# Earlier start of the expert down-projection matmuls, and a new order of the vector engine's end-of-step work

A Trainium2 kernel in raw Bass, reviewed for correctness before it was run.

## The reference

~~~python
import numpy as np
import jax
import jax.numpy as jnp
def _softmax(x, axis=-1):
    return jax.nn.softmax(x, axis=axis)
def _gelu(x):
    return jax.nn.gelu(x, approximate=True)
def _silu(x):
    return jax.nn.silu(x)
def _sigmoid(x):
    return jax.nn.sigmoid(x)
def _layernorm(x, axis=-1, eps=1e-05):
    m = jnp.mean(x, axis=axis, keepdims=True)
    v = jnp.var(x, axis=axis, keepdims=True)
    return (x - m) / jnp.sqrt(v + eps)
def _scatter_add(tgt, idx, src, axis=0):
    return tgt.at[idx].add(src)
def _segment_sum(src, seg, n):
    return jax.ops.segment_sum(src, seg, n)
kernel_name = 'mk_vit_tower_d1_tok_img768_r4_505d01'
def setup_inputs(seed: int=0):
    np.random.seed(seed)
    _w = jnp.asarray
    def _rec_inputs():
        import jax
        import jax.numpy as jnp
        _rk = jax.random.key(seed)
        x = 7.57192e-06 + 1.00007 * jax.random.normal(jax.random.fold_in(_rk, 1), (32, 3, 96, 96), jnp.float32)
        return x
    x = _rec_inputs()
    def _L0_tok_setup():
        import jax, jax.numpy as jnp
        import numpy as np
        K = 4
        STRIDE = 4
        EPS = 1e-05
        SLOPE = 0.01
        def conv2d(x, w, b, stride):
            out = jax.lax.conv_general_dilated(x, w, (stride, stride), 'VALID', dimension_numbers=('NCHW', 'OIHW', 'NCHW'))
            return out + b[None, :, None, None]
        def batchnorm(x, g, b, m, v):
            inv = g / jnp.sqrt(v + EPS)
            return x * inv[None, :, None, None] + (b - m * inv)[None, :, None, None]
        def leaky_relu(x):
            return jnp.where(x >= 0, x, SLOPE * x)
        def deform_conv(x, offset, w, b):
            B, C, H, W = x.shape
            Ho, Wo = (offset.shape[2], offset.shape[3])
            KK = K * K
            off = offset.reshape(B, KK, 2, Ho, Wo)
            kh = jnp.repeat(jnp.arange(K), K).astype(x.dtype)
            kw = jnp.tile(jnp.arange(K), K).astype(x.dtype)
            base_y = (jnp.arange(Ho) * STRIDE).astype(x.dtype)
            base_x = (jnp.arange(Wo) * STRIDE).astype(x.dtype)
            py = base_y[None, None, :, None] + kh[None, :, None, None] + off[:, :, 0]
            px = base_x[None, None, None, :] + kw[None, :, None, None] + off[:, :, 1]
            y0 = jnp.floor(py)
            x0 = jnp.floor(px)
            wy = py - y0
            wx = px - x0
            def corner(yc, xc):
                yi = yc.astype(jnp.int32)
                xi = xc.astype(jnp.int32)
                valid = (yi >= 0) & (yi < H) & (xi >= 0) & (xi < W)
                yi = jnp.clip(yi, 0, H - 1)
                xi = jnp.clip(xi, 0, W - 1)
                v = jax.vmap(lambda img, a, c: img[:, a, c])(x, yi, xi)
                return v * valid[:, None].astype(x.dtype)
            v00 = corner(y0, x0)
            v01 = corner(y0, x0 + 1)
            v10 = corner(y0 + 1, x0)
            v11 = corner(y0 + 1, x0 + 1)
            wy_ = wy[:, None]
            wx_ = wx[:, None]
            sampled = v00 * (1 - wy_) * (1 - wx_) + v01 * (1 - wy_) * wx_ + v10 * wy_ * (1 - wx_) + v11 * wy_ * wx_
            out = jnp.einsum('bckhw,ock->bohw', sampled, w.reshape(w.shape[0], C, KK))
            return out + b[None, :, None, None]
        key = jax.random.key(seed)
        ks = jax.random.split(key, 16)
        f32 = jnp.float32
        inp = {'x': jax.random.normal(ks[0], (64, 3, 224, 224), f32), 'stem_w': jax.random.normal(ks[1], (96, 3, 4, 4), f32) * 0.1, 'stem_b': jax.random.normal(ks[2], (96,), f32) * 0.05, 'bn1_g': jax.random.uniform(ks[3], (96,), f32, 0.5, 1.5), 'bn1_b': jax.random.normal(ks[4], (96,), f32) * 0.05, 'bn1_m': jax.random.normal(ks[5], (96,), f32) * 0.05, 'bn1_v': jax.random.uniform(ks[6], (96,), f32, 0.5, 1.5), 'off_w': jax.random.normal(ks[7], (32, 96, 4, 4), f32) * 0.02, 'off_b': jax.random.normal(ks[8], (32,), f32) * 0.02, 'dcn_w': jax.random.normal(ks[9], (192, 96, 4, 4), f32) * 0.05, 'dcn_b': jax.random.normal(ks[10], (192,), f32) * 0.05, 'bn2_g': jax.random.uniform(ks[11], (192,), f32, 0.5, 1.5), 'bn2_b': jax.random.normal(ks[12], (192,), f32) * 0.05, 'bn2_m': jax.random.normal(ks[13], (192,), f32) * 0.05, 'bn2_v': jax.random.uniform(ks[14], (192,), f32, 0.5, 1.5)}
        return inp
    _L0_tok_all = _L0_tok_setup()
    _L0_tok_in = {k: v for k, v in _L0_tok_all.items() if k in ('stem_w', 'stem_b', 'bn1_g', 'bn1_b', 'bn1_m', 'bn1_v', 'off_w', 'off_b', 'dcn_w', 'dcn_b', 'bn2_g', 'bn2_b', 'bn2_m', 'bn2_v')}
    del _L0_tok_all
    def _L0_attn_setup():
        import jax, jax.numpy as jnp
        import numpy as np
        import math
        B, N, C = (8, 1024, 192)
        H = 12
        DH = C // H
        M = 64
        LN_EPS = 1e-05
        def _phi(t, random_features):
            norm_sq = 0.5 * jnp.sum(t * t, axis=-1, keepdims=True)
            proj = jnp.einsum('bhnd,md->bhnm', t, random_features)
            return jnp.exp(proj - norm_sq) * (1.0 / math.sqrt(M))
        key = jax.random.key(seed)
        ks = jax.random.split(key, 7)
        x = jax.random.normal(ks[0], (B, N, C), dtype=jnp.float32)
        W_qkv = jax.random.normal(ks[1], (C, 3 * C), dtype=jnp.float32) * (1.0 / math.sqrt(C))
        W_proj = jax.random.normal(ks[2], (C, C), dtype=jnp.float32) * (1.0 / math.sqrt(C))
        b_proj = jnp.zeros((C,), dtype=jnp.float32)
        gamma = jnp.ones((C,), dtype=jnp.float32)
        beta = jnp.zeros((C,), dtype=jnp.float32)
        random_features = jax.random.normal(ks[3], (M, DH), dtype=jnp.float32) / math.sqrt(DH)
        return {'x': x, 'W_qkv': W_qkv, 'W_proj': W_proj, 'b_proj': b_proj, 'gamma': gamma, 'beta': beta, 'random_features': random_features}
    _L0_attn_all = _L0_attn_setup()
    _L0_attn_in = {k: v for k, v in _L0_attn_all.items() if k in ('W_qkv', 'W_proj', 'b_proj', 'gamma', 'beta', 'random_features')}
    del _L0_attn_all
    def _L0_ffn_setup():
        import jax, jax.numpy as jnp
        import numpy as np
        B, T, H, F, E = (128, 32, 192, 768, 3)
        key = jax.random.key(seed)
        ks = jax.random.split(key, 4)
        s = 0.02
        return {'x': jax.random.normal(ks[0], (B, T, H), jnp.float32), 'Wg': jax.random.normal(ks[1], (E, H), jnp.float32) * s, 'W1': jax.random.normal(ks[2], (E, H, F), jnp.float32) * s, 'b1': jnp.zeros((E, F), jnp.float32), 'W2': jax.random.normal(ks[3], (E, F, H), jnp.float32) * s, 'b2': jnp.zeros((E, H), jnp.float32)}
    _L0_ffn_all = _L0_ffn_setup()
    _L0_ffn_in = {k: v for k, v in _L0_ffn_all.items() if k in ('Wg', 'W1', 'b1', 'W2', 'b2')}
    del _L0_ffn_all
    return {'x': x, 'L0_tok_stem_w': _L0_tok_in['stem_w'], 'L0_tok_stem_b': _L0_tok_in['stem_b'], 'L0_tok_bn1_g': _L0_tok_in['bn1_g'], 'L0_tok_bn1_b': _L0_tok_in['bn1_b'], 'L0_tok_bn1_m': _L0_tok_in['bn1_m'], 'L0_tok_bn1_v': _L0_tok_in['bn1_v'], 'L0_tok_off_w': _L0_tok_in['off_w'], 'L0_tok_off_b': _L0_tok_in['off_b'], 'L0_tok_dcn_w': _L0_tok_in['dcn_w'], 'L0_tok_dcn_b': _L0_tok_in['dcn_b'], 'L0_tok_bn2_g': _L0_tok_in['bn2_g'], 'L0_tok_bn2_b': _L0_tok_in['bn2_b'], 'L0_tok_bn2_m': _L0_tok_in['bn2_m'], 'L0_tok_bn2_v': _L0_tok_in['bn2_v'], 'L0_attn_W_qkv': _L0_attn_in['W_qkv'], 'L0_attn_W_proj': _L0_attn_in['W_proj'], 'L0_attn_b_proj': _L0_attn_in['b_proj'], 'L0_attn_gamma': _L0_attn_in['gamma'], 'L0_attn_beta': _L0_attn_in['beta'], 'L0_attn_random_features': _L0_attn_in['random_features'], 'L0_ffn_Wg': _L0_ffn_in['Wg'], 'L0_ffn_W1': _L0_ffn_in['W1'], 'L0_ffn_b1': _L0_ffn_in['b1'], 'L0_ffn_W2': _L0_ffn_in['W2'], 'L0_ffn_b2': _L0_ffn_in['b2']}
def reference(x, L0_tok_stem_w, L0_tok_stem_b, L0_tok_bn1_g, L0_tok_bn1_b, L0_tok_bn1_m, L0_tok_bn1_v, L0_tok_off_w, L0_tok_off_b, L0_tok_dcn_w, L0_tok_dcn_b, L0_tok_bn2_g, L0_tok_bn2_b, L0_tok_bn2_m, L0_tok_bn2_v, L0_attn_W_qkv, L0_attn_W_proj, L0_attn_b_proj, L0_attn_gamma, L0_attn_beta, L0_attn_random_features, L0_ffn_Wg, L0_ffn_W1, L0_ffn_b1, L0_ffn_W2, L0_ffn_b2):
    import jax
    import jax.numpy as jnp
    def _L0_tok_ref(x, stem_w, stem_b, bn1_g, bn1_b, bn1_m, bn1_v, off_w, off_b, dcn_w, dcn_b, bn2_g, bn2_b, bn2_m, bn2_v):
        import jax, jax.numpy as jnp
        import numpy as np
        K = 4
        STRIDE = 4
        EPS = 1e-05
        SLOPE = 0.01
        def conv2d(x, w, b, stride):
            out = jax.lax.conv_general_dilated(x, w, (stride, stride), 'VALID', dimension_numbers=('NCHW', 'OIHW', 'NCHW'))
            return out + b[None, :, None, None]
        def batchnorm(x, g, b, m, v):
            inv = g / jnp.sqrt(v + EPS)
            return x * inv[None, :, None, None] + (b - m * inv)[None, :, None, None]
        def leaky_relu(x):
            return jnp.where(x >= 0, x, SLOPE * x)
        def deform_conv(x, offset, w, b):
            B, C, H, W = x.shape
            Ho, Wo = (offset.shape[2], offset.shape[3])
            KK = K * K
            off = offset.reshape(B, KK, 2, Ho, Wo)
            kh = jnp.repeat(jnp.arange(K), K).astype(x.dtype)
            kw = jnp.tile(jnp.arange(K), K).astype(x.dtype)
            base_y = (jnp.arange(Ho) * STRIDE).astype(x.dtype)
            base_x = (jnp.arange(Wo) * STRIDE).astype(x.dtype)
            py = base_y[None, None, :, None] + kh[None, :, None, None] + off[:, :, 0]
            px = base_x[None, None, None, :] + kw[None, :, None, None] + off[:, :, 1]
            y0 = jnp.floor(py)
            x0 = jnp.floor(px)
            wy = py - y0
            wx = px - x0
            def corner(yc, xc):
                yi = yc.astype(jnp.int32)
                xi = xc.astype(jnp.int32)
                valid = (yi >= 0) & (yi < H) & (xi >= 0) & (xi < W)
                yi = jnp.clip(yi, 0, H - 1)
                xi = jnp.clip(xi, 0, W - 1)
                v = jax.vmap(lambda img, a, c: img[:, a, c])(x, yi, xi)
                return v * valid[:, None].astype(x.dtype)
            v00 = corner(y0, x0)
            v01 = corner(y0, x0 + 1)
            v10 = corner(y0 + 1, x0)
            v11 = corner(y0 + 1, x0 + 1)
            wy_ = wy[:, None]
            wx_ = wx[:, None]
            sampled = v00 * (1 - wy_) * (1 - wx_) + v01 * (1 - wy_) * wx_ + v10 * wy_ * (1 - wx_) + v11 * wy_ * wx_
            out = jnp.einsum('bckhw,ock->bohw', sampled, w.reshape(w.shape[0], C, KK))
            return out + b[None, :, None, None]
        h = conv2d(x, stem_w, stem_b, 4)
        h = leaky_relu(batchnorm(h, bn1_g, bn1_b, bn1_m, bn1_v))
        offset = conv2d(h, off_w, off_b, 4)
        h = deform_conv(h, offset, dcn_w, dcn_b)
        h = leaky_relu(batchnorm(h, bn2_g, bn2_b, bn2_m, bn2_v))
        B, C, Ho, Wo = h.shape
        return h.reshape(B, C, Ho * Wo).transpose(0, 2, 1)
    def _L0_attn_ref(x, W_qkv, W_proj, b_proj, gamma, beta, random_features):
        import jax, jax.numpy as jnp
        import numpy as np
        import math
        B, N, C = (8, 1024, 192)
        H = 12
        DH = C // H
        M = 64
        LN_EPS = 1e-05
        def _phi(t, random_features):
            norm_sq = 0.5 * jnp.sum(t * t, axis=-1, keepdims=True)
            proj = jnp.einsum('bhnd,md->bhnm', t, random_features)
            return jnp.exp(proj - norm_sq) * (1.0 / math.sqrt(M))
        b, n, c = x.shape
        qkv = (x @ W_qkv).reshape(b, n, 3, H, DH)
        qkv = jnp.transpose(qkv, (2, 0, 3, 1, 4))
        q, k, v = (qkv[0], qkv[1], qkv[2])
        q_p = _phi(q, random_features)
        k_p = _phi(k, random_features)
        kv = jnp.einsum('bhnm,bhnd->bhmd', k_p, v)
        out = jnp.einsum('bhnm,bhmd->bhnd', q_p, kv)
        k_sum = jnp.sum(k_p, axis=2)
        normalizer = jnp.einsum('bhnm,bhm->bhn', q_p, k_sum)[..., None]
        out = out / (normalizer + 1e-06)
        x_attn = jnp.transpose(out, (0, 2, 1, 3)).reshape(b, n, c)
        x_attn = x_attn @ W_proj + b_proj
        y = x + x_attn
        mu = jnp.mean(y, axis=-1, keepdims=True)
        var = jnp.mean(jnp.square(y - mu), axis=-1, keepdims=True)
        return (y - mu) * jax.lax.rsqrt(var + LN_EPS) * gamma + beta
    def _L0_ffn_ref(x, Wg, W1, b1, W2, b2):
        import jax, jax.numpy as jnp
        import numpy as np
        B, T, H, F, E = (128, 32, 192, 768, 3)
        scores = jax.nn.softmax(jnp.mean(x, axis=1) @ Wg.T, axis=-1)
        _, idx = jax.lax.top_k(scores, 1)
        sel = idx[:, 0]
        h = jax.nn.gelu(jnp.einsum('bth,ehf->betf', x, W1) + b1[None, :, None, :], approximate=False)
        y = jnp.einsum('betf,efh->beth', h, W2) + b2[None, :, None, :]
        w = scores * jax.nn.one_hot(sel, E, dtype=scores.dtype)
        out = jnp.einsum('beth,be->bth', y, w)
        return out
    h = _L0_tok_ref(x, L0_tok_stem_w, L0_tok_stem_b, L0_tok_bn1_g, L0_tok_bn1_b, L0_tok_bn1_m, L0_tok_bn1_v, L0_tok_off_w, L0_tok_off_b, L0_tok_dcn_w, L0_tok_dcn_b, L0_tok_bn2_g, L0_tok_bn2_b, L0_tok_bn2_m, L0_tok_bn2_v)
    h = h + _L0_attn_ref(_layernorm(h, axis=-1), L0_attn_W_qkv, L0_attn_W_proj, L0_attn_b_proj, L0_attn_gamma, L0_attn_beta, L0_attn_random_features)
    h = h + _L0_ffn_ref(_layernorm(h, axis=-1), L0_ffn_Wg, L0_ffn_W1, L0_ffn_b1, L0_ffn_W2, L0_ffn_b2)
    return h
_drawn_inputs = setup_inputs
def setup_inputs(seed=0):
    import zlib
    import numpy as np
    out = dict(_drawn_inputs(seed))
    spreads = {'L0_attn_b_proj': (0.0, 0.1),
     'L0_attn_gamma': (1.0, 0.2),
     'L0_attn_beta': (0.0, 0.1),
     'L0_ffn_b1': (0.0, 0.8),
     'L0_ffn_b2': (0.0, 0.375)}
    factors = {'L0_attn_random_features': 3.378, 'L0_ffn_W1': 3.221, 'L0_ffn_W2': 2.885}
    for name, (base, spread) in spreads.items():
        noise = np.random.default_rng([zlib.crc32(name.encode()), seed]).standard_normal(out[name].shape)
        drawn = base * np.exp(spread * noise) if base else spread * noise
        out[name] = jnp.asarray(drawn.astype(out[name].dtype))
    for name, factor in factors.items():
        out[name] = (out[name] * factor).astype(out[name].dtype)
    return out
~~~

## The kernel before

This version passed the check below.

Parts that the change does not touch are left out, as marked.

~~~python
from contextlib import ExitStack
import numpy as np
import concourse.bass as bass
from concourse import mybir
F32 = mybir.dt.float32
I32 = mybir.dt.int32
ALU = mybir.AluOpType
ACT = mybir.ActivationFunctionType
AX = mybir.AxisListType
IMAGES, CIN, SIDE = 32, 3, 96
STRIDE = 4
C1, C2 = 96, 192
GRID = SIDE // STRIDE
OUT_SIDE = GRID // STRIDE
STEM_K = CIN * STRIDE * STRIDE
STEM_ROWS = 64 + STEM_K
TOK_IMG = OUT_SIDE * OUT_SIDE
TAPS = STRIDE * STRIDE
GROUP = 8
GROUPS = IMAGES // GROUP
SUB = GROUP // 2
ROWS = SUB * GRID
TOK = GROUP * TOK_IMG
SUBTOK = TOK // 2
COLS = TOK * TAPS // 128
FULL = TOK // 128
REST = TOK - 128 * FULL
BATCH = 4
BATCHES = COLS // BATCH
SLOTS = 6
CHUNKS = BATCH * C1 // 128
QUADS = TAPS // BATCH
CELL = 4 * C1
PIXEL = 2 * C1
PAD = GRID
HEADS, DH, M = 12, 16, 64
PAIRS = HEADS // 2
QK = 2 * C2 // 128
QUAD = 32
VW = DH + 1
EXPERTS, FF = 3, 768
FCH = FF // 128
TILES = ((0, 108), (108, 108), (216, 72))
TT = 108
ROWTILES = ((0, 128), (128, 128), (256, 32))
SPREAD = 128 * (FULL + 1)
ADDS = ((0, 0), (0, 1), (0, 2), (1, 2), (1, 1), (1, 0), (2, 2), (2, 0), (2, 1))
WIDE = 128
PART = C2 - WIDE
SLOPE = 0.01
EPS = 1e-5
# ... lines 52 to 56 left out
ROOT = root_factors()
def tables():
# ... lines 59 to 71 left out
    spread_tok = np.concatenate([np.arange(TOK), np.tile(np.arange(128 * FULL, TOK), QUADS - 1)])
# ... lines 73 to 83 left out
def build(nc, a, out):
    a = dict(a)
    w = {n.split("_", 2)[2] if n.startswith("L0_") else n: ap for n, ap in a.items()}
    cells = [nc.dram_tensor(f"cells{g}", (PAD + GROUP * GRID * GRID, PIXEL), F32, kind="Internal").ap() for g in range(GROUPS)]
    out_rows = out.rearrange("b t c -> (b t) c")
    with ExitStack() as ctx:
        def sb(name, shape, dt=F32):
            return ctx.enter_context(nc.sbuf_tensor(name, shape, dt))
        def sem(name):
            return ctx.enter_context(nc.semaphore(name))
# ... lines 94 to 112 left out
        w_up = sb("w_up", [128, EXPERTS, FF])
        w_up_rest = sb("w_up_rest", [128, EXPERTS, FCH // 2, 128])
        w_down = sb("w_down", [128, EXPERTS, FCH, C2])
        b_up = sb("b_up", [128, EXPERTS * FCH])
        b_down = sb("b_down", [128, EXPERTS, C2])
        gamma = sb("gamma_sb", [128, C2])
# ... lines 119 to 142 left out
        QP_END = 3 * HEADS * M + PAIRS * TOK
# ... lines 144 to 149 left out
        bn_nat, gate_nat = qk[0:15, 0, 0:96], qk[0:EXPERTS, 1, 0:C2]
        bup_nat = qk[0:EXPERTS * FCH, 2, 0:128]
        feat_nat = qk[0:M, 3, 0:8 * DH].rearrange("m (h d) -> m h d", h=8)
        mv = sb("mv", [TT, 3, 3, HEADS * VW])
# ... lines 154 to 173 left out
        gates = sb("gates", [128, 3, EXPERTS])
        hid = sb("hid", [128, 2, FCH, TOK])
        y = sb("y", [128, 3, C2])
        y_parts = sb("y_parts", [128, C2])
        flat = ring[:, :, :, :].rearrange("p s b c -> p (s b c)")
        HALF = GRID * C1
# ... lines 180 to 182 left out
        H_AT = 2 * CHUNKS * 128
# ... lines 184 to 191 left out
        banks = ctx.enter_context(nc.psum_tensor("bank", [128, 8, 512], F32))
# ... lines 193 to 229 left out
        gate_chain, logit_chain, logit_ready, prob_exp = sem("gate_chain"), sem("logit_chain"), sem("logit_ready"), sem("prob_exp")
        up_mm, gelu_done, down_mm, y_added = sem("up_mm"), sem("gelu_done"), sem("down_mm"), sem("y_added")
        y_biased, stored = sem("y_biased"), sem("stored")
        edges, edges_later, table_in = sem("edges"), sem("edges_later"), sem("table_in")
        pool_turns, dve_turns = sem("pool_turns"), sem("dve_turns")
        still = h3[:, :, :].rearrange("p t c -> p (t c)")[:, 0:512]
        IN_SBUF = 2
        THIRD_BANKS = (7, 4, 5, 6, 7, 5, 7, 4, 3, 2, 7, 4)
        RSQRT = 7
        MOMENTS = 7 + RSQRT
        EXPS, FEATS = 7, 5
# ... lines 241 to 249 left out
        EARLY = 3
        ROWS_ON_DVE = (range(1, 12, 2), (1, 3, 4), (8,), ())
        STORE_PARTS = (3, 3, 3, 1)
        NAT_GATE, NAT_UP, NAT_FEAT = 376, 392, 416
        HALF_CELLS = PAD + (SUB * GRID - 1) * GRID
        DOWN_PLACES = (((7, 0), (4, 0), (4, 256)), ((7, 256), (4, 0), (4, 256)), ((7, 0), (4, 0), (6, 0)))
# ... lines 256 to 297 left out
        def h_window(g, s, kh, kw):
# ... lines 299 to 302 left out
            if s == 0:
                return bass.AP(hid, at, [[2 * FCH * TOK, C1]] + steps)
            return bass.AP(shared, H_AT + at, [[TAPS * TOK, C1]] + steps)
        def bn_done(g, n):
# ... lines 307 to 328 left out
        def _(sp):
# ... lines 330 to 409 left out
            for dst, name in ((gamma, "gamma"), (beta, "beta"), (b_proj, "b_proj")):
                sp.dma_start(dst[:, :], w[name].partition_broadcast(128)).then_inc(ld_attn, 16)
            def step(g, has_last, has_next):
                if g == 0:
                    store_half(1, 1, STORE_PARTS[1])
# ... lines 415 to 427 left out
        def _(pool):
# ... lines 429 to 499 left out
            gather(0)
            def step(g, has_last, has_next):
                if g == 0:
                    pool.wait_ge(edges_later, 32 * (GROUPS - 1))
                if has_next:
                    gather(g + 1)
            steps(step)
        @block.tensor
        def _(pe):
# ... lines 509 to 598 left out
            def natural():
                pe.wait_ge(ld_nat, 16 * 3)
                pe.wait_ge(idx_chain, 1)
                for kt, (first, last) in enumerate(((0, WIDE), (WIDE, C2))):
                    pe.transpose(ps[4][0:last - first, NAT_GATE + 4 * kt:NAT_GATE + 4 * kt + 3], gate_nat[:, first:last], ident[0:3, 0:3])
                pe.transpose(ps[4][:, NAT_UP:NAT_UP + EXPERTS * FCH], bup_nat[:, :], ident[0:18, 0:18])
                pe.transpose(ps[4][:, NAT_FEAT:NAT_FEAT + 64], feat_nat[:, :, :].rearrange("m h d -> m (h d)"),
                             ident[0:64, 0:64]).then_inc(nat_mm, 1)
# ... lines 607 to 693 left out
            def dcn_first():
# ... lines 695 to 784 left out
                offset_half(2, 1)
            def dcn(g, has_last, has_next):
                for k in range(BATCHES):
                    dcn_turn(g, k)
# ... lines 789 to 811 left out
            def value_wide(t):
                t0, n = TILES[t]
                pe.matmul(ps[t][0:n, 0:C2], lnT[:, 0, t0:t0 + n], w_v[:, 0, :], start=True, stop=False)
            def value_rest(t, i):
                t0, n = TILES[t]
                pe.matmul(ps[t][0:n, 0:C2], lnT[lower(i), 1, t0:t0 + n], w_v[lower(i), 1, :],
                          start=False, stop=True).then_inc(v_mm, 1)
            def qkv(g, has_last, has_next):
                if has_last:
                    pe.wait_ge(gelu_done, 18 * (g - 1) + 12)
                    pe.wait_ge(y_added, 9 * (g - 1) + 1)
                if g == 0:
                    pe.wait_ge(bn_evac, bn_done(2, 12))
                    pe.wait_ge(xt_evac, 18)
                pe.wait_ge(t2_evac, 3 * g + 1)
                qk_wide(g, 2)
                qk_wide(g, 1)
                if g < 2:
                    pe.wait_ge(idx_chain, 11 * (g + 2) + 1)
                else:
                    pe.wait_ge(y_added, 9 * (g - 1) + 5)
                qk_wide(g, 0)
                pe.wait_ge(t2_evac, 3 * (g + 1))
                for t in (2, 0, 1):
                    value_wide(t)
                qk_rest(2, 0)
                qk_rest(1, 1)
                qk_rest(0, 0)
                value_rest(2, 1)
                value_rest(0, 0)
                value_rest(1, 1)
            def k_features(t, pairs, first):
                t0, n = TILES[t]
                for part in range(2):
                    for i, p in enumerate(pairs):
                        r, c = (6 + p) % 4, (6 + p) // 4
                        mm = pe.matmul(ps[first + i][0:n, 128 * t:128 * t + 128], qk[quad(r), QK * part + c, t0:t0 + n],
                                       w_feat[quad(r), part, :], start=(part == 0), stop=(part == 1), skip_group_check=True)
                return mm
            def q_features(pairs, first):
                for part in range(2):
                    for i, p in enumerate(pairs):
                        r = p % 4
                        mm = pe.matmul(ps[first + i][:, 0:TOK], w_feat[quad(r), part, :], qk[quad(r), QK * part + p // 4, :],
                                       start=(part == 0), stop=(part == 1))
                        if part == 1 and i % 2 == 1:
                            mm.then_inc(feat_mm, 1)
            def features(g):
                pe.wait_ge(q_copied, QK * (g + 1))
                pe.wait_ge(q_squared, QK * g + 1)
                for t in range(3):
                    mm = k_features(t, (2, 3, 4, 5), 4)
                mm.then_inc(feat_mm, 1)
                pe.wait_ge(q_squared, QK * g + 2)
                pe.wait_ge(v_evac, 3 * g + 1)
                for t in range(3):
                    mm = k_features(t, (0, 1), 2)
                mm.then_inc(feat_mm, 1)
                pe.wait_ge(q_squared, QK * g + 3)
                pe.wait_ge(exp_done, EXPS * g + 2)
                q_features((0, 1, 2, 3), 4)
                pe.wait_ge(exp_done, EXPS * g + 4)
                q_features((4, 5), 2)
            def kv_sums(g):
                pe.wait_ge(v_evac, 3 * (g + 1))
                for u in range(6):
                    t, b = u // 2, u % 2
                    n = TILES[t][1]
                    ni = n // TOK_IMG
                    if u == 2:
                        pe.wait_ge(exp_done, EXPS * g + 5)
                    if u >= 3:
                        pe.wait_ge(kv_lo, 6 * g + (u - 2))
                        pe.wait_ge(kv_hi, 6 * g + (u - 2))
                    for i in range(3):
                        p = 3 * b + i
                        mm = pe.matmul(kv_bank(u)[:, 102 * i:102 * i + 34 * ni], kp[0:n, t, 128 * p:128 * p + 128],
                                       mv[0:n, t, 0:ni, 34 * p:34 * p + 34], start=True, stop=True)
                    mm.then_inc(kv_mm, 1)
            def attend(g):
                pe.wait_ge(exp_done, EXPS * (g + 1))
                for u in range(6):
                    t, b = u // 2, u % 2
                    t0, n = TILES[t]
                    ni = n // TOK_IMG
                    pe.wait_ge(kv_lo, 6 * g + (u + 1))
                    pe.wait_ge(kv_hi, 6 * g + (u + 1))
                    if u >= 2:
                        pe.wait_ge(o_evac, 6 * g + (u - 1))
                    for i in range(3):
                        p = 3 * b + i
                        mm = pe.matmul(ps[2 + b][0:n, 102 * i:102 * i + 34 * ni], qp[:, p, t0:t0 + n],
                                       kv[:, t, p, 0:ni, :], start=True, stop=True)
                    mm.then_inc(out_mm, 1)
                    if g == 0 and b == 1:
                        stem_x(3, 0, t, t + 1)
            def project(g):
                pe.wait_ge(t3_evac, 3 * g + 1)
                for tiles in ((0, 1), (2,)):
                    if g == 0 and tiles == (2,):
                        pe.wait_ge(bn_evac, bn_done(3, 2))
                    for t in tiles:
                        t0, n = ROWTILES[t]
                        pe.matmul(ps[2 + t][0:n, 0:C2], lnT[:, 0, t0:t0 + n], w_proj[:, 0, :], start=True, stop=False)
                    pe.wait_ge(t3_evac, 3 * (g + 1))
                    for t in tiles:
                        t0, n = ROWTILES[t]
                        pe.matmul(ps[2 + t][0:n, 0:C2], lnT[lower(t % 2), 1, t0:t0 + n], w_proj[lower(t % 2), 1, :],
                                  start=False, stop=True).then_inc(proj_mm, 1)
            def logits(g):
                pe.wait_ge(rt_copied, g + 1)
                for kt, rows in enumerate((WIDE, PART)):
                    mm = pe.matmul(ps[3][0:GROUP, 0:EXPERTS], xbar[0:rows, kt, :], w_gate[0:rows, kt, :], start=(kt == 0), stop=(kt == 1))
                mm.then_inc(logit_mm, 1)
            def spread_gates(g):
                pe.wait_ge(chosen_ready, g + 1)
                for t in range(FULL + 1):
                    mm = pe.matmul(ps[4][:, 4 * t:4 * t + 3], spread[0:GROUP, 128 * t:128 * t + 128], chosen[:, :], start=True, stop=True)
                mm.then_inc(spread_mm, 1)
            def up_wide(g, e, q):
                for f in (2 * q, 2 * q + 1):
                    n = FCH * e + f
                    if n == 0:
                        pe.wait_ge(t4_evac, 3 * g + 1)
                    elif n == 1 and later(g):
                        pe.wait_ge(y_added, 9 * (g - 1) + 7)
                    elif up_free(g, n) > 0:
                        pe.wait_ge(gelu_done, 18 * g + up_free(g, n))
                    pe.matmul(up_bank(g, n)[:, 0:TOK], w_up[:, e, 128 * f:128 * f + 128], xfT[:, 0, :], start=True, stop=False)
            def up_rest(g, e, q):
                if e == 0 and q == 0:
                    pe.wait_ge(t4_evac, 3 * (g + 1))
                for i in range(2):
                    pe.matmul(up_bank(g, FCH * e + 2 * q + i)[:, 0:TOK], w_up_rest[lower(i), e, q, :], xfT[lower(i), 1, :],
                              start=False, stop=True).then_inc(up_mm, 1)
            def up(g, e, q):
                up_wide(g, e, q)
                up_rest(g, e, q)
            def down(g, e, t):
                t0, n = ROWTILES[t]
                pe.wait_ge(gelu_done, 18 * g + 6 * (e + 1))
                if e == 0 and t == 1:
                    pe.wait_ge(gates_ready, g + 1)
                if e == 0 and t == 0 and later(g):
                    pe.wait_ge(y_rest, g)
                elif e == 0 and t == 0:
                    pe.wait_ge(ld_down, 16 * 4)
                if e == 1:
                    pe.wait_ge(y_added, 9 * g + 3)
                if e == 2 and t == 1:
                    pe.wait_ge(y_added, 9 * g + 5)
                for f in range(FCH):
                    if t < FULL:
                        mm = pe.matmul(down_out(e, t), hid[:, e % 2, f, t0:t0 + n],
                                       w_down[:, e, f, :], start=(f == 0), stop=(f == FCH - 1))
                    else:
                        q = f % 4
                        mm = pe.matmul(down_out(e, t)[32 * q:32 * q + 32, :], hid[:, e % 2, f, t0:t0 + n],
                                       w_down[:, e, f, :], start=(f < 4), stop=(f + 4 >= FCH), skip_group_check=True)
                mm.then_inc(down_mm, 1)
            pe.wait_ge(still_zero, 1)
            still_products(3, 512)
            pe.wait_ge(ld_stem, 48)
            pe.wait_ge(zeroed, 2)
            pe.wait_ge(ld_bn, 16 * 10)
            pe.transpose(ps[5][0:96, 192:207], bn_nat[:, :], ident[0:15, 0:15])
            pe.transpose(ps[5][0:STEM_ROWS, 0:96], stem_nat[:, :], ident[0:96, 0:96]).then_inc(nat_mm, 1)
            still_products(2, 256)
            pe.wait_ge(xr_zeroed, 1)
            pe.wait_ge(nat_evac, 1)
            pe.wait_ge(bn_chain, 1)
            stem_x(0, 0)
            stem_products(0, 0, 0, 4)
            stem_x(0, 1, 0, 1)
            stem_products(0, 0, 4, 6)
            pe.wait_ge(ld_off, 16)
            for k in range(TAPS):
                mm = pe.transpose(ps[0][0:C1, 32 * k:32 * k + 32],
                                  off_nat.rearrange("o (c k) -> o c k", k=TAPS)[:, :, k], ident[0:32, 0:32])
            mm.then_inc(nat_mm, 1)
            for j in range(3):
                if j < 2:
                    stem_x(0, 1, j + 1, j + 2)
                stem_products(0, 1, 2 * j, 2 * j + 2)
            pe.wait_ge(nat_evac, 2)
            for u in range(6):
                row_unit(0, u)
            def step(g, has_last, has_next):
                if has_last:
                    logits(g - 1)
                if g >= 2:
                    fold_experts(g - 2)
                if has_last:
                    dcn(g, has_last, has_next)
                else:
                    dcn_first()
                if not has_last:
                    pe.wait_ge(ld_attn, 16 * 12)
                    pe.wait_ge(ld_img, 16)
                    pe.wait_ge(feat_ready, 1)
                if g == 1:
                    stem_rows(3)
                if g < 2:
                    for done, count in last_rows(g + 2, 11):
                        pe.wait_ge(done, count)
                channels(g, xn, xn_ready, t2_mm, ROWTILES)
                if g < 2:
                    offsets_by_token(g + 2)
                qkv(g, has_last, has_next)
                features(g)
                kv_sums(g)
                attend(g)
                if has_last:
                    up_wide(g - 1, 2, 0)
                channels(g, xa, xa_ready, t3_mm, TILES, early_stem=(g == 0))
                if g == 0:
                    stem_products(3, 0, 2, 4)
                if has_last:
                    up_rest(g - 1, 2, 0)
                project(g)
                if g == 0:
                    stem_products(3, 0, 4, 6)
                    stem_x(3, 1)
                    stem_products(3, 1)
                if has_last:
                    up(g - 1, 2, 1)
                    down(g - 1, 1, 0)
                    up(g - 1, 2, 2)
                    down(g - 1, 2, 2)
                    down(g - 1, 2, 0)
                channels(g, xf, xf_ready, t4_mm, ROWTILES)
                if g == 0:
                    pe.wait_ge(bn_evac, bn_done(3, 12))
                if not has_last:
                    pe.wait_ge(ld_up, 16 * 9)
                if has_last:
                    down(g - 1, 2, 1)
                up(g, 0, 0)
            steps(step)
            g = GROUPS - 1
            logits(g)
            fold_experts(g - 1)
            up(g, 0, 1)
            up(g, 0, 2)
            up(g, 1, 0)
            up(g, 1, 1)
            spread_gates(g)
            for u, (e, t) in enumerate(ADDS):
                if u == 0:
                    up(g, 1, 2)
                elif e == 1:
                    up(g, 2, u % 3)
                down(g, e, t)
            fold_experts(g)
        @block.scalar
        def _(act):
            def stem_xt(g, s=1, first=0, last=3):
                for j in range(first, last):
                    act.wait_ge(stem_mm, 12 * g + 2 * s * (j + 1))
                    act.wait_ge(xt_mm, 6 * g + 3 * s + j + 1)
                    act.activation(xt[:, 4 * j:4 * j + 4, :], ps[5 + (3 * s + j) % 2][0:STEM_ROWS, 0:4 * ROWS],
                                   ACT.Copy).then_inc(xt_evac, 1)
            def stem_bn(g, s, begin=0, end=6):
                if later(g):
                    act.wait_ge(h_stored[s], stored_by(g - 1))
                for i in range(begin, end, 2 if g == 0 else 1):
                    n = 6 * s + i
                    act.wait_ge(stem_mm, 12 * g + n + 1)
                    first = 8 * (i // 2) + i % 2
                    act.activation(h[:, s, first:first + 7:2, :], stem_bank(g, n)[0:C1, 0:4 * ROWS], ACT.Identity,
                                   bias=bn_bias[:, 0:1], scale=bn_scale[:, 0:1]).then_inc(bn_evac, 1)
            def row_copy(g, u):
                s, j = u // 6, u % 6
                if g == 2:
                    act.wait_ge(off_mm, 2 + s + 1)
                act.wait_ge(ht_mm, 12 * g + u + 1)
                act.activation(row_home(g, s)[:, 4 * j:4 * j + 4, :], row_bank(g, u)[0:ROWS, 0:4 * C1],
                               ACT.Copy).then_inc(rows_act, 1)
            def stem_ht(g):
                for u in range(12):
                    row_copy(g, u)
            def stem_turned(n):
                g, u = n // 6, n % 6
                act.wait_ge(stem_mm, 12 * g + 2 * (u - 2))
                act.wait_ge(xt_mm, n + 1)
                j = u % 3
                act.activation(xt[:, 4 * j:4 * j + 4, :], turn_bank(g, u)[0:STEM_ROWS, 0:4 * ROWS], ACT.Copy).then_inc(xt_evac, 1)
            def stem_scaled(n, first_chunk=0, last_chunk=2):
                g, u = n // 6, n % 6
                half, j = u // 3, u % 3
                if g == 1:
                    act.wait_ge(off_mm, half + 1)
                for i in range(2 * u + first_chunk, 2 * u + last_chunk):
# ... lines 1105 to 1147 left out
            def last_pieces(g, k):
# ... lines 1149 to 1156 left out
                elif k == 7 and g == 0:
                    gelus(g, 1, 4, 2)
            def combine(g, has_last):
                if later(g):
                    act.wait_ge(out_mm, 6 * g)
# ... lines 1162 to 1300 left out
            def outputs_first(g):
                for u in range(6):
# ... lines 1303 to 1308 left out
                    if g == 0 and b == 1:
                        stem_xt(3, 0, t, t + 1)
            def gelus(g, e, start=0, count=FCH):
                if e >= 2:
                    act.wait_ge(down_mm, 9 * g + 3 * (e - 1))
                for f in range(start, start + count):
                    n = FCH * e + f
                    act.wait_ge(up_mm, 18 * g + n + 1)
                    act.activation(hid[:, e % 2, f, :], up_bank(g, n)[:, 0:TOK], ACT.Gelu,
                                   bias=b_up[:, n:n + 1]).then_inc(gelu_done, 1)
            def prob_exps(g):
                act.wait_ge(logit_ready, g + 1)
# ... lines 1321 to 1341 left out
            for u in (0, 2, 4):
                row_copy(0, u)
            def step(g, has_last, has_next):
                if has_last:
                    gelus(g - 1, 0, 0, 2)
                if g == 0:
                    combine_first()
                else:
                    combine(g, has_last)
                if g == 1:
                    stem_ht(3)
# ... lines 1353 to 1362 left out
                if has_last:
                    gelus(g - 1, 2)
                if has_next:
                    combine_start(g + 1)
                if g == 0:
# ... lines 1368 to 1376 left out
        def _(dve):
# ... lines 1378 to 1428 left out
            def sample_corners(g):
# ... lines 1430 to 1437 left out
                chain.end()
            def combine(g, first, last):
                chain = Chain(dve, comb_chain, g, 2 * BATCH * BATCHES, 2 * BATCH * first)
                for k in range(first, last):
# ... lines 1442 to 1541 left out
            def norms_out(g):
# ... lines 1543 to 1561 left out
                chain.end()
            def image_sums(g):
                dve.wait_ge(t4_evac, 3 * g + 1)
                dve.tensor_reduce(xbar[:, 0, :], xfT[:, 0, :].rearrange("c (i t) -> c i t", t=TOK_IMG), AX.X, ALU.add)
# ... lines 1566 to 1588 left out
            def gates_copy(g):
# ... lines 1590 to 1593 left out
                dve.wait_ge(gates_ready, g + 1)
            def add_experts(g, first, last):
                if first == 0:
                    dve.wait_ge(stored, 48 * g + 1)
# ... lines 1598 to 1606 left out
                for u in range(first, last):
                    if ADDS[u] != (1, 0):
                        add_down(g, u)
            def add_down(g, u):
                e, t = ADDS[u]
                together = {(0, 1): (0, 2), (1, 2): (1, 1), (1, 0): (2, 0)}.get((e, t), (e, t))
                dve.wait_ge(down_mm, 9 * g + ADDS.index(together) + 1)
                dve.wait_ge(y_biased, 9 * g + u + 1)
                if t < FULL:
                    dve.scalar_tensor_tensor(y[:, t, :], down_out(e, t), gates[:, t, e:e + 1],
                                             y[:, t, :], ALU.mult, ALU.add).then_inc(y_added, 1)
                elif e == 0:
                    dve.wait_ge(y_folded, g)
                    dve.tensor_scalar(y_parts[:, :], down_out(e, t), gates[:, t, e:e + 1], None, ALU.mult).then_inc(y_added, 1)
                else:
                    dve.wait_ge(y_added, 9 * g + ADDS.index((e - 1, t)) + 1)
                    dve.scalar_tensor_tensor(y_parts[:, :], down_out(e, t), gates[:, t, e:e + 1],
                                             y_parts[:, :], ALU.mult, ALU.add).then_inc(y_added, 1)
            def rest_sum(g):
                dve.wait_ge(y_folded, g + 1)
                dve.tensor_tensor(y[0:REST, FULL, :], ps[7][0:REST, 256:256 + C2], y[0:REST, FULL, :], ALU.add).then_inc(y_rest, 1)
            dve.memset(still[:, :], 0.0).then_inc(still_zero, 1)
            dve.memset(ones, 1.0).then_inc(ones_ready, 1)
            dve.memset(xr[:, :, :, STEM_K:64], 0.0).then_inc(xr_zeroed, 1)
            dve.wait_ge(nat_mm, 1)
            dve.tensor_copy(w_stem[:, :], ps[5][0:STEM_ROWS, 0:96]).then_inc(nat_evac, 1)
            chain = Chain(dve, bn_chain, 0, 2 + RSQRT + 3)
            chain.link(dve.tensor_copy(bn[:, :, :], ps[5][0:96, 192:207]))
            chain.link(dve.tensor_scalar(bn_tmp[:, 0, :], bn[:, 4, :], EPS, None, ALU.add))
            rsqrt(chain, bn_scale[:, :], bn_tmp[:, 0, :], bn_tmp[:, 1, :].bitcast(I32), bn_bias[:, :])
            chain.link(dve.tensor_tensor(bn_scale[:, :], bn_scale[:, :], bn[:, 1, :], ALU.mult))
            chain.link(dve.tensor_tensor(bn_bias[:, :], bn[:, 0, :], bn[:, 3, :], ALU.subtract))
            chain.link(dve.tensor_tensor(bn_bias[:, :], bn_bias[:, :], bn_scale[:, :], ALU.mult))
            dve.tensor_tensor(bn_bias[:, :], bn_bias[:, :], bn[:, 2, :], ALU.add).then_inc(bn_ready, 1)
            chain.end()
            dve.wait_ge(bn_ready, 1)
            for j in range(3):
                stem_bn_odd(0, j, j + 1)
                leaky(0, 0, j, j + 1)
            dve.wait_ge(nat_mm, 2)
            dve.tensor_copy(w_off[:, :, :], ps[0][0:C1, 0:512]).then_inc(nat_evac, 1)
            for j in range(3):
                stem_bn_odd(1, j, j + 1)
                leaky(0, 1, j, j + 1)
            dve.wait_ge(zeroed, 4)
            for u in (1, 3, 5):
                row_copy(0, u)
            dve.wait_ge(ld_offb, 16)
            dve.wait_ge(ld_small, 16 * 6)
            def natural():
                dve.wait_ge(nat_mm, 3)
                dve.tensor_copy(w_gate[:, 0, :], ps[4][:, NAT_GATE:NAT_GATE + 3])
                dve.tensor_copy(w_gate[0:PART, 1, :], ps[4][0:PART, NAT_GATE + 4:NAT_GATE + 7])
                dve.tensor_copy(b_up[:, :], ps[4][:, NAT_UP:NAT_UP + EXPERTS * FCH])
                dve.tensor_tensor(w_feat[:, 0, :].rearrange("p (h m) -> p h m", h=2),
                                  ps[4][:, NAT_FEAT:NAT_FEAT + 64].unsqueeze(1).to_broadcast([128, 2, M]),
                                  headmask[:, :].rearrange("p (h m) -> p h m", h=2), ALU.mult).then_inc(nat_evac, 1)
                for t in range(3):
                    unit = mv[:, t, :, :].rearrange("t i (h c) -> t i h c", c=VW)[:, :, :, DH]
                    ins = dve.tensor_copy(unit, own[:, :].unsqueeze(2).to_broadcast([TT, 3, HEADS]))
                ins.then_inc(feat_ready, 1)
            def combine_first():
                part_copy(0)
                sample_points(0)
                row_copy(0, 7)
                row_copy(0, 9)
                sample_corners(0)
                row_copy(0, 11)
                leaky(1, 0, 0, 1)
                dcn_weights(1)
                dcn_weights(3)
                leaky(1, 0, 1, 2)
                combine(0, 0, 1)
                dcn_weights(5)
                natural()
                row_copy(1, 1)
                leaky(1, 0, 2, 3)
                leaky(1, 1, 0, 1)
                combine(0, 1, 2)
                leaky(1, 1, 1, 2)
                row_copy(1, 3)
                leaky(1, 1, 2, 3)
                row_copy(1, 4)
                combine(0, 2, 3)
                leaky(2, 0, 0, 1)
                part_copy(1)
                combine(0, 3, 4)
                combine(0, 4, 5)
                sample_points(1)
                leaky(2, 0, 1, 2)
                leaky(2, 0, 2, 3)
                sample_corners(1)
                combine(0, 5, 6)
                leaky(2, 1, 0, 1)
                combine(0, 6, 7)
                leaky(2, 1, 1, 2)
                combine(0, 7, 8)
                combine(0, 8, 9)
                leaky(2, 1, 2, 3)
                row_copy(2, 8)
                dcn_tokens(0, range(FULL))
                dcn_tokens(0, (FULL,))
            dve.wait_ge(table_in, 1)
            def step(g, has_last, has_next):
                if has_last:
                    gate_logits(g - 1)
                    if g >= 2:
                        rest_sum(g - 2)
                    combine(g, 2, 3)
                    gate(g - 1)
                    combine(g, 3, 5)
                    gates_copy(g - 1)
                    combine(g, 5, 7)
                    add_experts(g - 1, 0, 3)
                    combine(g, 7, BATCHES)
                    if g == 1:
                        leaky(3, 0)
                        leaky(3, 1)
                        add_experts(0, 3, 5)
                if has_last:
                    dcn_tokens(g, range(FULL))
                    dcn_tokens(g, range(FULL, FULL + 1))
                else:
                    combine_first()
                if not has_last:
                    dve.wait_ge(ld_attn, 16 * 12)
                norm_in(g)
                if g >= 2:
                    add_experts(g - 1, 3, 5)
                if g < 2:
                    part_copy(g + 2)
                    sample_points(g + 2)
                q_copies(g)
                values(g)
                if g < 2:
                    sample_corners(g + 2)
                add_biases(g)
                kv_low(g)
                outputs(g)
                norms_out(g)
                if has_next:
                    combine(g + 1, 0, 1)
                if has_last:
                    add_experts(g - 1, 5, 9)
                image_sums(g)
                if has_next:
                    combine(g + 1, 1, 2)
                if not has_last:
                    dve.wait_ge(ld_down, 16 * 4)
            steps(step)
            gate_logits(GROUPS - 1)
            rest_sum(GROUPS - 2)
            gate(GROUPS - 1)
            gates_copy(GROUPS - 1)
            add_experts(GROUPS - 1, 0, 3)
            add_experts(GROUPS - 1, 3, 5)
            add_experts(GROUPS - 1, 5, 9)
            rest_sum(GROUPS - 1)
_INS = ["x", "L0_tok_stem_w", "L0_tok_stem_b", "L0_tok_bn1_g", "L0_tok_bn1_b", "L0_tok_bn1_m", "L0_tok_bn1_v",
        "L0_tok_off_w", "L0_tok_off_b", "L0_tok_dcn_w", "L0_tok_dcn_b", "L0_tok_bn2_g", "L0_tok_bn2_b", "L0_tok_bn2_m",
        "L0_tok_bn2_v", "L0_attn_W_qkv", "L0_attn_W_proj", "L0_attn_b_proj", "L0_attn_gamma", "L0_attn_beta",
        "L0_attn_random_features", "L0_ffn_Wg", "L0_ffn_W1", "L0_ffn_b1", "L0_ffn_W2", "L0_ffn_b2"]
def kernel(**inputs):
    import numpy as _np
    import concourse.bacc as _bacc
    from concourse import mybir as _mybir
    from concourse.bass_utils import run_bass_kernel_spmd as _run
    nc = _bacc.Bacc("TRN2", target_bir_lowering=False, num_devices=1)
    arrays, aps = {}, {}
    for name in _INS:
        x = _np.ascontiguousarray(inputs[name])
        arrays[f"in_{name}_dram"] = x
        aps[name] = nc.dram_tensor(f"in_{name}_dram", x.shape, _mybir.dt.from_np(x.dtype), kind="ExternalInput").ap()
    for name, x in tables().items():
        arrays[f"table_{name}_dram"] = x
        aps[name] = nc.dram_tensor(f"table_{name}_dram", x.shape, _mybir.dt.from_np(x.dtype), kind="ExternalInput").ap()
    out = nc.dram_tensor("out_0_dram", (IMAGES, TOK_IMG, C2), _mybir.dt.float32, kind="ExternalOutput").ap()
    build(nc, aps, out)
    r = _run(nc, [arrays], core_ids=[0])
    return r.results[0]["out_0_dram"]
~~~

## The change

The down-projection of each expert contracts over six chunks of the hidden layer, and each chunk becomes usable as its GELU finishes. The change lets the tensor engine begin once the first four chunks are ready and waits for the last two only before it needs them, so PE work overlaps the final two activations. On the vector engine, the remaining expert additions and the per-image sums move ahead of the first two combine batches of the next group. The last addition, which depends on the latest down-projection, goes after the sums, so routing data and freed PSUM banks become available sooner.

~~~diff
--- before.py
+++ after.py
@@ -948,9 +948,9 @@
                 up_wide(g, e, q)
                 up_rest(g, e, q)
             def down(g, e, t):
                 t0, n = ROWTILES[t]
-                pe.wait_ge(gelu_done, 18 * g + 6 * (e + 1))
+                pe.wait_ge(gelu_done, 18 * g + 6 * (e + 1) - 2)
                 if e == 0 and t == 1:
                     pe.wait_ge(gates_ready, g + 1)
                 if e == 0 and t == 0 and later(g):
                     pe.wait_ge(y_rest, g)
@@ -960,8 +960,10 @@
                     pe.wait_ge(y_added, 9 * g + 3)
                 if e == 2 and t == 1:
                     pe.wait_ge(y_added, 9 * g + 5)
                 for f in range(FCH):
+                    if f == FCH - 2:
+                        pe.wait_ge(gelu_done, 18 * g + 6 * (e + 1))
                     if t < FULL:
                         mm = pe.matmul(down_out(e, t), hid[:, e % 2, f, t0:t0 + n],
                                        w_down[:, e, f, :], start=(f == 0), stop=(f == FCH - 1))
                     else:
@@ -1743,15 +1745,15 @@
                 add_biases(g)
                 kv_low(g)
                 outputs(g)
                 norms_out(g)
+                if has_last:
+                    add_experts(g - 1, 5, 8)
+                image_sums(g)
+                if has_last:
+                    add_experts(g - 1, 8, 9)
                 if has_next:
-                    combine(g + 1, 0, 1)
-                if has_last:
-                    add_experts(g - 1, 5, 9)
-                image_sums(g)
-                if has_next:
-                    combine(g + 1, 1, 2)
+                    combine(g + 1, 0, 2)
                 if not has_last:
                     dve.wait_ge(ld_down, 16 * 4)
             steps(step)
             gate_logits(GROUPS - 1)
~~~

## The check

The check is the build for the chip, then a run in the instruction-level simulator with its race detector on. The run must end, and the outputs must be finite and agree with the reference within bounds. The ways it can end:

A. it passes
B. a data race: two accesses to the same memory (SBUF, PSUM or DRAM) that nothing orders, a PSUM bank conflict among them
C. a semaphore race: a wait that different increments can meet, or an increment or clear that is not ordered with a wait and can change what the wait sees
D. deadlock or hang: instructions wait on each other for ever, whether the build finds the cycle, the simulator stops, or the run times out
E. NaN or inf turns up in an output or on the way
F. wrong values: finite, but they differ from the reference by more than the check allows
G. a read of memory that was never written or still holds another tile's data, or an access out of bounds
H. the build refuses the kernel: no space, an operand or instruction that the hardware rules do not allow, or a check of the builder such as low-precision accumulation
I. the chip stops the program with an error

## The review, before the run

**1. The weaker wait at the head of `down` (most risk).**

The old line `pe.wait_ge(gelu_done, 18 * g + 6 * (e + 1))` did two jobs. It proved that all six chunks of `hid` were written. It also proved that ACT had finished reading every `up_bank` of that expert.

The new head wait, `... - 2`, covers only f = 0..3. The second wait, at `f == FCH - 2`, protects the `hid` operands of f = 4 and 5. It comes after four matmuls have already written `down_out(e, t)`. So each output bank must differ from the banks that GELUs 6e+4 and 6e+5 still read.

`DOWN_PLACES[e][t]` puts experts 0 and 1 in banks 7 and 4. It puts (2,0) in 7, (2,1) in 4 and (2,2) in bank 6.

`up_bank` is not shown, so its banks have to be inferred:
- `up_wide` makes n = 1 of the next group wait for `y_added` at 9(g-1)+7. That is the count at which (2,2) has been read out, so n = 1 lives in bank 6.
- Bank 7 cannot hold an up result beside `down(g - 1, 1, 0)`, which waits for no expert-2 GELU.
- `project` writes banks 2, 3 and 4, and `up_wide` has no wait on its readers.
- `qkv` waits for `gelu_done` at +12 before its wide products, which fits ups living in banks it reuses.

This points to a ring over banks 5 and 6, with odd n in 6. A four-bank ring starting 5, 6 would also put n = 17 in bank 6.

Trace of `up(g - 1, 2, 2)` followed by `down(g - 1, 2, 2)`:
- The ups write n = 16 to bank 5 and n = 17 to bank 6.
- The head wait passes at count 16, so GELUs 16 and 17 are still owed.
- For t = 2 the matmuls f = 0..3 write all four partition quadrants of bank 6, columns 0:192, with `start=True`.
- GELU 17 reads bank 6, columns 0:288, with nothing ordering it before those writes.

The pre-activation would be overwritten, and PE and ACT would share a bank and quadrant. The Trainium skill's PSUM page makes that a collision even at different addresses. The old wait at 18 closed this. Expert 2, tile 2 is the first expert-2 down both in the step and in the tail, so no earlier wait covers it.

**2. Operands and counts of `down`.**

Chunks f = 4 and 5 are read only after the full count. `gelus` issues n in ascending order with one increment each, so count 6e+4 does mean f = 0..3. The extra wait changes no increment, and `down_mm` still gets one per call. Within a group, reuse of `hid[:, e % 2]` is held by `act.wait_ge(down_mm, 9 * g + 3 * (e - 1))`. Safe.

**3. Other down banks.**

Bank 4 is guarded by `gates_ready` and by `y_added` at +3 and +5. Bank 7 is guarded by `y_rest` and `y_added`. The pairing in `together` keeps DVE from reading (1,0) before (2,0) has finished in bank 7. These waits are explicit and unchanged.

**4. Splitting `add_experts(g - 1, 5, 9)`.**

The ranges 5..8 and 8..9 cover the same four additions, so `y_added` should still reach nine per group. The loop skips (1,0), so omitted lines must issue it. If they key on `first` or on the units in range, the split is harmless. Only a test on `last == 9` would break it.

**5. Deadlock over the new DVE order.**

`image_sums` waits for `t4_evac` at 3g+1. PE reaches `channels(g, xf, ...)` without needing add (2,1) or the next group's combine. Of DVE's counts, `down(g - 1, 2, 1)` waits only for `y_added` at +5. The n = 1 wait needs +7, which the first range supplies.

One place stays open. ACT runs `combine_start(g + 1)` after `gelus(g - 1, 2)`, probably before the t4 evacuation. If it waited for DVE's batch 0, the new order would be a cycle. It more likely waits only on gathered data.

**6. Combine batches.**

`combine(g + 1, 0, 2)` covers the same range on the same chain, only later. Pool's slot reuse just waits longer. Numerics, shapes and dtypes are unchanged.

**Least trusted:** `down(g - 1, 2, 2)` in bank 6 against the GELU of n = 17.

Chances: A 22%, B 60%, C 2%, D 8%, E 1%, F 5%, G 1%, H 1%, I 0%.

Forecast: B

## The result

The version failed with a data race.

~~~text
PsumBankConflict: PSUM bank conflict (core 0): Activation READ(bank) and the earlier PE WRITE(bank) both use PSUM bank 6, partitions 0-31, and nothing orders them: the earlier instruction is PE instruction #982 and engine Activation is only synchronized with PE instructions through #981. Two engines may not access one 2048-byte PSUM bank within the same 32-partition quadrant at the same time, reads included and whether or not their bytes overlap (here partitions 0-31 on PE and 0-127 on Activation): the bank is one single-ported RAM per partition and the hardware does not arbitrate. On trn2 the NEFF runs to completion and NRT reports TRAINIUM_NC_ERROR_TYPE_PSUM_COLLISION (NRT_EXEC_COMPLETED_WITH_ERR, code 1004), a colliding read can return corrupted data and a colliding Activation or DVE write is mostly dropped; measured for every pairing of a PE write, an Activation read or write and a DVE read or write in one block, clean across quadrants and across banks. Order the two with a semaphore wait, or put them on different banks. (neuron-cc's scheduler fences such pairs, in a pass concourse does not run; Tile serializes the accesses to each PSUM bank.)
Prior Instruction I-2276 :  PE Matmult wait:S[gelu_done]>=16 out=[dt.float32@bank_set+3072:[[4096, 32], [1, 192]]] in=[dt.float32@w_down_set+2304:[[3456, 128], [1, 192]], dt.float32@hid_set+256:[[3456, 128], [1, 32]]] start_tensor_calc=True stop_tensor_calc=False tile_size=(128, 32) tile_position=(0, 0) 
Current Instruction I-3868 : ACT Activation wait:S[up_mm]>=18 out=[dt.float32@hid_set+1440:[[3456, 128], [1, 288]]] in=[dt.float32@bank_set+3072:[[4096, 128], [1, 288]], dt.float32@b_up_set+17:[[18, 128], [1, 1]], 1, 0] func=ActivationFunctionType.Gelu  update:S[gelu_done]++1
~~~

## The repair

A later version passed the same check. Against the failing version:

~~~diff
--- before.py
+++ after.py
@@ -38,19 +38,19 @@
 QK = 2 * C2 // 128
 QUAD = 32
 VW = DH + 1
 EXPERTS, FF = 3, 768
 FCH = FF // 128
 TILES = ((0, 108), (108, 108), (216, 72))
 TT = 108
 ROWTILES = ((0, 128), (128, 128), (256, 32))
 SPREAD = 128 * (FULL + 1)
-ADDS = ((0, 0), (0, 1), (0, 2), (1, 2), (1, 1), (1, 0), (2, 2), (2, 0), (2, 1))
+ADDS = ((0, 0), (0, 1), (0, 2), (1, 2), (1, 1), (1, 0), (2, 0), (2, 2), (2, 1))
 WIDE = 128
 PART = C2 - WIDE
 SLOPE = 0.01
 EPS = 1e-5
 def root_factors():
     lead = 0.27375925
     scale = lead ** 0.25
     factors = ((-0.90371225, 1.70764180), (-4.24306449, 5.26800198))
     return scale, *((b * scale, c * scale * scale) for b, c in factors)
@@ -928,19 +928,19 @@
                 for t in range(FULL + 1):
                     mm = pe.matmul(ps[4][:, 4 * t:4 * t + 3], spread[0:GROUP, 128 * t:128 * t + 128], chosen[:, :], start=True, stop=True)
                 mm.then_inc(spread_mm, 1)
             def up_wide(g, e, q):
                 for f in (2 * q, 2 * q + 1):
                     n = FCH * e + f
                     if n == 0:
                         pe.wait_ge(t4_evac, 3 * g + 1)
                     elif n == 1 and later(g):
-                        pe.wait_ge(y_added, 9 * (g - 1) + 7)
+                        pe.wait_ge(y_added, 9 * (g - 1) + 8)
                     elif up_free(g, n) > 0:
                         pe.wait_ge(gelu_done, 18 * g + up_free(g, n))
                     pe.matmul(up_bank(g, n)[:, 0:TOK], w_up[:, e, 128 * f:128 * f + 128], xfT[:, 0, :], start=True, stop=False)
             def up_rest(g, e, q):
                 if e == 0 and q == 0:
                     pe.wait_ge(t4_evac, 3 * (g + 1))
                 for i in range(2):
                     pe.matmul(up_bank(g, FCH * e + 2 * q + i)[:, 0:TOK], w_up_rest[lower(i), e, q, :], xfT[lower(i), 1, :],
                               start=False, stop=True).then_inc(up_mm, 1)
@@ -1033,20 +1033,20 @@
                 project(g)
                 if g == 0:
                     stem_products(3, 0, 4, 6)
                     stem_x(3, 1)
                     stem_products(3, 1)
                 if has_last:
                     up(g - 1, 2, 1)
                     down(g - 1, 1, 0)
                     up(g - 1, 2, 2)
+                    down(g - 1, 2, 0)
                     down(g - 1, 2, 2)
-                    down(g - 1, 2, 0)
                 channels(g, xf, xf_ready, t4_mm, ROWTILES)
                 if g == 0:
                     pe.wait_ge(bn_evac, bn_done(3, 12))
                 if not has_last:
                     pe.wait_ge(ld_up, 16 * 9)
                 if has_last:
                     down(g - 1, 2, 1)
                 up(g, 0, 0)
             steps(step)
~~~

## Which parts matter

Each of these was run through the same check:

- only the part of the repair at lines 47 to 47 (from `ADDS = ((0, 0), (0, 1), (0, 2), (1, 2), (1, 1), (1, 0), (2, 2), (2, 0)`) of the failing version: failed with a data race, as before
- only the part of the repair at lines 937 to 937 (from `pe.wait_ge(y_added, 9 * (g - 1) + 7)`) of the failing version: failed with a data race, as before
- only the part of the repair at lines 1042 to 1043 (from `down(g - 1, 2, 2)`) of the failing version: failed with a data race, as before
- the repair without its part at lines 47 to 47 (from `ADDS = ((0, 0), (0, 1), (0, 2), (1, 2), (1, 1), (1, 0), (2, 2), (2, 0)`) of the failing version: failed with a data race, as before
- the repair without its part at lines 937 to 937 (from `pe.wait_ge(y_added, 9 * (g - 1) + 7)`) of the failing version: failed with a data race ("PsumBankConflict: PSUM bank conflict (core 0): PE WRITE(bank) and the earlier DVE READ(bank) both use PSUM bank 6, partitions 0-31, and nothing orders them: the earlier instruction is DVE instruction #583 and engine PE is only synchronized with DVE instructions through #582. Two engines may not access one 2048-byte PSUM bank within the same 32-partition quadrant at the same time, reads included and whether or not their bytes overlap (here partitions 0-127 on DVE and 0-127 on PE): the bank is one single-ported RAM per partition and the hardware does not a")
- the repair without its part at lines 1042 to 1043 (from `down(g - 1, 2, 2)`) of the failing version: failed with a data race, as before

## Why

**The fault.** The lines at fault are in `down`. The head wait became `pe.wait_ge(gelu_done, 18 * g + 6 * (e + 1) - 2)`, and the full wait moved inside the loop, under `if f == FCH - 2:`. For the operands this is sound: count 6e+4 proves that chunks f = 0..3 of `hid` are written, and f = 4, 5 still wait for the full count.

The old wait also proved that ACT had finished reading the last up-projection bank of that expert. The first four matmuls of `down` write their output bank before the full wait, and for at least one unit that bank is an up bank. `DOWN_PLACES` sends (2, 2) to `(6, 0)`.

**The message, decoded.** The PE instruction waits for `gelu_done` >= 16, which is 18·0 + 6·3 − 2, so it is group 0, expert 2.
- Its output starts at element 3072 = 6·512, which is bank 6.
- Its operand `w_down_set+2304` is 2·6·192, so e = 2 and f = 0. `hid_set+256` is the row start of tile 2.
- This is therefore the first matmul of `down(g - 1, 2, 2)` with g - 1 = 0.

The ACT instruction writes `hid_set+1440` = 5·288, with bias column 17. It is the GELU of n = 17 and reads 288 columns of bank 6.

That GELU waits for `up_mm` >= 18, which reaches only PE instruction #981. The matmul is #982. PE waits for 16 GELUs, and n = 17 is the eighteenth. Neither wait covers the other instruction, so the two accesses to bank 6 are unordered.

In code order `up(g - 1, 2, 2)` stands directly before `down(g - 1, 2, 2)`. The unit between them and safety, `down(g - 1, 2, 0)`, came only afterwards.

**The repair.** It keeps the weak head wait and changes which unit meets it first. `down(g - 1, 2, 0)` now runs before `down(g - 1, 2, 2)`. It writes bank 7, and its own wait before f = 4 demands count 18. PE runs in order, so `down(g - 1, 2, 2)` writes bank 6 only after GELU 17. This is a cure: a real wait now orders the pair.

The three parts belong together.
- The swap at lines 1042 to 1043 reorders the units inside the step.
- `ADDS` at line 47 reorders them in the tail, where `for u, (e, t) in enumerate(ADDS):` issues the downs. It also keeps `add_down`'s `down_mm` counts in line with PE order.
- With (2, 2) now at index 7, its addition is the eighth, so `up_wide`'s wait for n = 1 goes from +7 to +8.

The runs agree. Each part alone failed, and the repair without any one part failed. Without the +8, the message changes to a PE write of bank 6 against an earlier DVE read of it: n = 1 could overwrite (2, 2) before DVE had read it. For the run without the `ADDS` part no full message is printed. The tail's old order is a possible cause there.

**Unrelated lines.** The new DVE order, with `add_experts` split at 8, `image_sums` in between and `combine(g + 1, 0, 2)` last, stays in the version that passes. So do the early starts for experts 0 and 1.

A smaller repair would keep the old full wait at the head for the unit (2, 2) only (not run).

## On a chip

It could also do harm on a chip, depending on timing. The Trainium skill's page "PSUM — Partial Sum Buffer" says that a PE write and a ScalarE read of one bank and quadrant at the same time raise a collision error (status 1004) and that the read mostly returns wrong data. Even without an overlap in time, a matmul with `start=True` landing before the GELU would replace columns 0:192 of its input on the 32 partitions that the matmul writes, which follows from the code.

## The review in hindsight

The review forecast B and named the exact pair: `down(g - 1, 2, 2)` in bank 6 against the GELU of n = 17. The deciding step was seeing that the old line "did two jobs", so that a wait for `hid` operands also protected PSUM banks. The bank of n = 17 had to be inferred, since `up_bank` is left out. Reading bank 6 for n = 1 from its wait on `y_added` at +7 was sound, because that is the count of the (2, 2) addition in bank 6. That n = 17 shares the bank rested on an assumed ring of two or four banks; the message confirms bank 6 for n = 17.

One supporting argument was weak. The `gelu_done` wait at +12 in `qkv` was said to fit "ups living in banks it reuses", but the banks of `qk_wide` are not printed, so that wait does not show which banks the ups use.

The deadlock it left open over `combine_start` did not occur: the repaired version keeps the new DVE order and passes.

## What to carry to other kernels

Before a wait is weakened or moved later, list everything it ordered: the operands it made ready, and also the readers whose buffers the following instructions overwrite. In a loop that accumulates into PSUM, the first matmul already writes the output bank, so the other engines' earlier accesses to that bank and quadrant must be ordered before the first iteration, whatever the later operands need. When the order of units changes, every count that numbers those units has to be checked again; here the repair without the shift from +7 to +8 raced on the same bank.
